# A change to a kernel

A Trainium2 kernel in raw Bass. Each change is traced through the code before it is run; then its result is given, and at the end why.

## The inputs

From the reference program:

~~~python
kernel_name = 'mk_seq_postln_d1_jaxref_r4_1a6f00'
~~~

The reference program's inputs, by name, type and shape:

~~~text
L0_attn_hidden_states: float32 [8, 512, 256]
L0_attn_Wq: float32 [256, 256]
L0_attn_Wk: float32 [256, 256]
L0_attn_fc1_w: float32 [16, 1]
L0_attn_fc1_b: float32 [16]
L0_attn_fc2_w: float32 [256, 16]
L0_attn_fc2_b: float32 [256]
L0_ffn_P_w: float32 [64, 256]
L0_ffn_U1: float32 [12, 64]
L0_ffn_U2: float32 [12, 64]
L0_ffn_U3: float32 [12, 64]
L0_ffn_W1: float32 [12, 256, 256]
L0_ffn_W2: float32 [12, 256, 256]
L0_ffn_b2: float32 [12, 256]
~~~

## The kernel

This version passes the check below. Parts that the changes do not touch are left out, as marked.

~~~python
from contextlib import ExitStack
import numpy as np
import concourse.bass as bass
from concourse import mybir
ALU = mybir.AluOpType
ACT = mybir.ActivationFunctionType
AX = mybir.AxisListType
ENGINE = mybir.EngineType
F32 = mybir.dt.float32
F16 = mybir.dt.float16
BF16 = mybir.dt.bfloat16
I32 = mybir.dt.int32
U32 = mybir.dt.uint32
P = 128
DIM = 256
NC = DIM // P
NSEQ, SEQ = 8, 512
TPS = SEQ // P
NT = NSEQ * TPS
INNER = 16
PAD = 32
NE = 12
NS = NE + 1
TOPK = 3
NR = 3
NM = 2
REC = 4
NREC = NE // TOPK
GROUPS = TPS * NM
EPS = 1e-5
# ... lines 31 to 34 left out
C_MASK = C_IDENT + P
C_TRI = C_MASK + P
C_PICK = C_TRI + GROUPS * NE
C_EVEC = C_PICK + GROUPS * NREC * REC
C_ONES = C_EVEC + 1
NCONST = C_ONES + 1
def shape_constants():
# ... lines 42 to 45 left out
    assert half == P
    c[:, C_COS:C_COS + SEQ] = np.cos(ang).T
    c[:, C_SIN:C_SIN + SEQ] = np.sin(ang).T
    c[:, C_IDENT:C_IDENT + P] = np.eye(P)
    q, k = np.arange(P)[:, None], np.arange(P)[None, :]
    c[:, C_MASK:C_MASK + P] = np.where(k > q, MASKED, 0.0)
    n = GROUPS * NE
    i, j = np.arange(n)[:, None], np.arange(n)[None, :]
# ... lines 54 to 63 stand in the diff
    return c
def build(nc, x, xT, wqkT, gate, fc2, p_w, uT, w1T, w2T, b2e, constb, constf, out):
    ctx = ExitStack()
    with ctx:
        def sb(name, shape, dt):
            return ctx.enter_context(nc.sbuf_tensor(name, shape, dt))
        def ps(name, shape, dt=F32):
            return ctx.enter_context(nc.psum_tensor(name, shape, dt))
        def sem(name):
            return ctx.enter_context(nc.semaphore(name))
        xs = sb("xs", [P, NT, DIM], F32)
        x1 = sb("x1", [P, TPS, DIM], F32)
        x1T = sb("x1T", [P, NT, 2, NC, P], F16)
        W = sb("W", [P, NM, NS, 2, NC * DIM], F16)
        xTb = sb("xTb", [P, 2, NC, SEQ], F32)
        wqk = sb("wqk", [P, NC, 4, P], F32)
# ... lines 80 to 86 stand in the diff
        uTs = sb("uTs", [64, NR * NE], F32)
        MT = sb("MT", [P, 2, NC, NR * NE], F16)
        MTf = sb("MTf", [P, NC, NR * NE], F32)
        qk = sb("qk", [P, 2, NC, SEQ], BF16)
        xcos = sb("xcos", [P, 2, NC, SEQ], BF16)
        xsin = sb("xsin", [P, 2, NC, SEQ], BF16)
        qkr = sb("qkr", [P, 2, NC, SEQ], BF16)
        expd = sb("expd", [P, 2, SEQ], BF16)
        o = sb("o", [P, 2, TPS], F32)
        hg = sb("hg", [P, TPS, PAD], F32)
        hgT = sb("hgT", [P, P], F32)
        stats = sb("stats", [P, TPS, 6], F32)
        mv = sb("mv", [P, TPS, 2], F32)
# ... lines 100 to 115 stand in the diff
        used = sb("used", [GROUPS * NE, 1], F32)
        usedb = sb("usedb", [GROUPS * NE, 1], BF16)
        rank = sb("rank", [GROUPS * NE, 1], F32)
        onehot = sb("onehot", [GROUPS * NE, GROUPS * NREC * REC], BF16)
        ids = sb("ids", [1, NT, NREC, NM, REC], I32)
        wtmp = sb("wtmp", [P, 2, NC * DIM], F32)
# ... lines 122 to 125 left out
        scale = sb("scale", [P, 3], F32)
        iscale = sb("iscale", [P, 3], F32)
        cscale = sb("cscale", [P, NR], F32)
        acc1 = sb("acc1", [P, 2, DIM], F32)
        hact = sb("hact", [P, 2, DIM], F32)
        hT = sb("hT", [P, 2, 2, NC, P], F16)
        st2 = sb("st2", [P, 2, 6], F32)
        mv2 = sb("mv2", [P, 2, 2], F32)
# ... lines 134 to 140 stand in the diff
        ld_w = sem("ld_w")
        proj_done = sem("proj_done")
        qk_copied = sem("qk_copied")
        rope_done = sem("rope_done")
        score_done = sem("score_done")
        exp_done = sem("exp_done")
# ... lines 147 to 157 stand in the diff
        z_done = sem("z_done")
        z_copied = sem("z_copied")
        ez_in = sem("ez_in")
        ez_done = sem("ez_done")
        mask_done = sem("mask_done")
        count_done = sem("count_done")
        used_done = sem("used_done")
        rank_done = sem("rank_done")
# ... lines 166 to 176 stand in the diff
        amaxa_done = sem("amaxa_done")
        scale_done = sem("scale_done")
# ... lines 179 to 184 stand in the diff
        pool_step = sem("pool_step")
        m1_done = sem("m1_done")
        m1_init = sem("m1_init")
        m1_free = sem("m1_free")
# ... lines 189 to 202 left out
        def const(col, n, rows=P):
            return cb[0:rows, col:col + n]
        def wait(eng, s, value):
            if not (isinstance(value, int) and value <= 0):
                eng.wait_ge(s, value)
        def hold(eng, s, value):
            eng.wait_ge(s, value)
# ... lines 210 to 220 stand in the diff
                step(t, t < NT, 1 <= t <= NT, t >= 2)
        def load_ids(engine, t):
            _, v = nc.values_load_multi_w_load_instructions(
                ids[0:1, t, 0, :, :].rearrange("p m r -> p (m r)"), engines=[engine], min_val=0, max_val=NE,
                skip_runtime_bounds_check_because="an id is a sum of one-hot entries times 1..12")
            return v[0:REC], v[REC:2 * REC]
        def further_groups(eng, engine, first, t, m, group):
# ... lines 228 to 242 left out
        def _(sp):
            def load_seq(b):
                wait(sp, proj_done, 4 * (b - 1) if not isinstance(b, int) or b > 1 else 0)
                parity = b % 2
                sp.dma_start(xTb[:, bass.ds(parity, 1), :, :].rearrange("p a c n -> p (a c) n"),
                             xT[bass.ds(b, 1), :, :, :].rearrange("a p c n -> p (a c) n")).then_inc(ld_seq, 16)
                sp.dma_start(xs[:, bass.ds(b * TPS, TPS), :],
                             x[bass.ds(b, 1), :, :, :].rearrange("a t p d -> p (a t) d")).then_inc(ld_seq, 16)
            load_seq(0)
            sp.dma_start(pws[:, :, :], p_w.rearrange("k (c p) -> k c p", c=NC)).then_inc(ld_const, 16)
            sp.dma_start(uTs[:, :], uT).then_inc(ld_const, 16)
            sp.dma_start(fc2s[:, :], fc2).then_inc(ld_const, 16)
            sp.dma_start(b2s[:, :], b2e).then_inc(ld_const, 16)
            sp.wait_ge(ld_seq, 32)
            load_seq(1)
            for m, w in ((0, w1T), (1, w2T)):
                sp.dma_start(Wf[:, m * NS + 1:(m + 1) * NS, :], w.rearrange("p e n -> p e n")).then_inc(ld_w, 16)
                sp.wait_ge(ld_w, 16 * (m + 1))
            with sp.Fori(2, NSEQ) as b:
                sp.wait_ge(ld_seq, 32 * b)
                load_seq(b)
            with sp.Fori(0, NT) as t:
                sp.wait_ge(y_done, t + 1)
                sp.dma_start(out[bass.ds(t, 1), :, :].rearrange("a p d -> p (a d)"),
                             xs[:, bass.ds(t, 1), :].rearrange("p a d -> p (a d)")).then_inc(stored, 16)
            sp.wait_ge(stored, 16 * NT)
        @block.gpsimd
        def _(pool):
            steps = [0]
            def link(ins):
                steps[0] += 1
                ins.then_inc(pool_step, 1)
                pool.wait_ge(pool_step, steps[0])
            pool.memset(minus_half[:, :], -0.5).then_inc(zero_done, 1)
            pool.memset(C[:, :, :, 0:1], 0.0).then_inc(zero_done, 1)
            pool.memset(C3[:, :, :], 0.0).then_inc(zero_done, 1)
# ... lines 279 to 295 stand in the diff
                    link(pool.tensor_copy(W[:, m, e, 0, :], tmp))
                    pool.tensor_tensor(W[:, m, e, 1, :], tmp, W[:, m, e, 0, :], ALU.subtract).then_inc(w_split, 1)
            base = steps[0]
            with pool.Fori(0, NT, 2) as t:
                for p in range(2):
                    hold(pool, mv2_done, t + p + 1)
                    pool.tensor_scalar(ve2[:, p:p + 1], mv2[:, p, 1:2], EPS, 0.0, ALU.add, ALU.add)\
                        .then_inc(pool_step, 1)
                    pool.wait_ge(pool_step, t + (base + p + 1))
                    pool.tensor_tensor(rstd2[:, p:p + 1], ve2[:, p:p + 1], minus_half[:, 0:1], ALU.pow)\
                        .then_inc(rstd2_done, 1)
        @block.scalar
        def _(act):
            act.dma_start(wqk[:, :, :, :], wqkT).then_inc(ld_const, 16)
# ... lines 310 to 349 stand in the diff
                if second:
                    act.wait_ge(hT_done, t)
                    act.activation(hT[:, 1 - p, 0, :, :].rearrange("p c n -> p (c n)"), bank[HT][:, 0:DIM], ACT.Copy,
                                   scale=ipow2[:, 0:1]).then_inc(hhi_done, 1)
                if first:
                    v, _ = load_ids(ENGINE.Activation, t)
                    act.wait_ge(m1_done, TOPK * t + 1)
                    b = MIX1[(TOPK * p) % 2]
                    act.activation(acc1[:, p, :], bank[b][:, 0:DIM], ACT.Copy,
                                   scale=C[:, t, 0, bass.ds(v[0], 1)])\
# ... lines 360 to 421 stand in the diff
                            pe.matmul(sc[:, 0:n], qkr[:, 0, c, t * P:(t + 1) * P], qkr[:, 1, c, 0:n],
# ... lines 423 to 457 stand in the diff
            mm.then_inc(M_done, 1)
            by_sequence(step)(pe)
            extras = pe.alloc_register("pe_extras")
            pe.reg_mov(extras, 0)
            def slot(where, lhs, m, e, s):
                k = 0
                for c in range(NC):
                    for hx, hw in ((0, 0), (0, 1), (1, 0)):
                        mm = pe.matmul(where[:, 0:DIM], lhs(hx, c),
# ... lines 467 to 469 left out
                mm.then_inc(s, 1)
# ... lines 471 to 480 left out
            def ffn(t, first, second, third):
# ... lines 482 to 493 left out
                if second:
                    pe.wait_ge(gelu_done, t)
                    pe.wait_ge(hlo_done, t)
                    for c in range(NC):
                        tr = pe.transpose(bank[HT][:, c * P:(c + 1) * P], hact[:, 1 - p, c * P:(c + 1) * P], identf[:, :])
                    tr.then_inc(hT_done, 1)
                if first:
                    v = loaded[t][0]
                    for j in range(TOPK):
                        if j < 2:
                            pe.wait_ge(m1_free, 2 * t + (j + 1))
                        else:
                            further(v, lambda hx, c: x1T[:, t, hx, c, :], 0, t)
# ... lines 507 to 513 stand in the diff
            def chain(s, per):
                count = [0, 0]
                def start(base):
                    count[0], count[1] = base, 0
                def link(ins, alone=False):
                    count[1] += 1
                    ins.then_inc(s, 1)
                    (hold if alone else wait)(*((dve, s, count[0] + count[1])))
                def end():
                    assert count[1] == per, count[1]
                return start, link, end
# ... lines 525 to 531 stand in the diff
                if not isinstance(b, int):
                    dve.wait_ge(score_done, TPS * b)
                cos = const(C_COS, SEQ).unsqueeze(1).to_broadcast([P, 4, SEQ])
                sin = const(C_SIN, SEQ).unsqueeze(1).to_broadcast([P, 4, SEQ])
                flat = [a[:, :, :, :].rearrange("p a c n -> p (a c) n") for a in (qk, xcos, xsin)]
                attn(dve.tensor_tensor(flat[1], flat[0], cos, ALU.mult))
                attn(dve.tensor_tensor(flat[2], flat[0], sin, ALU.mult))
# ... lines 539 to 580 stand in the diff
                        mx = dve.max(top8[:, g, :], zs[:, g, :])
                    route(mx, alone=True)
                    for g in range(n):
                        mi = dve.max_index(idx8[:, g, :], top8[:, g, :], zs[:, g, :])
                    route(mi)
                    dve.tensor_tensor(ez[:, :, :], zs[:, :, :], top8[:, :, 0:1].to_broadcast([P, n, NE]), ALU.subtract)\
                        .then_inc(ez_in, 1)
                    lanes = iota12[:, :].unsqueeze(1).to_broadcast([P, n, NE])
                    for j in range(TOPK):
# ... lines 590 to 636 stand in the diff
            for m in range(NM):
                dve.wait_ge(ld_w, 16 * (m + 1))
                dve.tensor_reduce(amax[:, m:m + 1], Wf[:, m * NS + 1:(m + 1) * NS, :], AX.XY, ALU.max,
# ... lines 640 to 642 left out
            setup(dve.tensor_scalar(pow2[:, :].bitcast(U32), amaxa[:, :].bitcast(U32), 0x7F800000, None,
                                    ALU.bitwise_and))
            setup(dve.reciprocal(ipow2[:, :], pow2[:, :]))
            setup(dve.tensor_scalar(scale[:, :], ipow2[:, :], 256.0, None, ALU.mult))
            setup(dve.tensor_scalar(iscale[:, :], pow2[:, :], 1.0 / 256.0, None, ALU.mult))
            setup(dve.memset(cscale[:, :], 1.0))
            setup(dve.tensor_copy(cscale[:, 0:1], iscale[:, 0:1]))
            setup(dve.tensor_tensor(cscale[:, 1:2], iscale[:, 1:2], pow2[:, 0:1], ALU.mult))
            dve.sem_inc(scale_done, 1)
            setup(dve.tensor_scalar(MTf[:, :, :], MTf[:, :, :], scale[:, 2:3], None, ALU.mult))
# ... lines 653 to 661 stand in the diff
                dve.scalar_tensor_tensor(sums, where[:, 0:DIM], C[:, t, m, bass.ds(e, 1)], sums, ALU.mult, ALU.add)\
                    .then_inc(s, 1)
            def further(first, sums, t, m):
# ... lines 665 to 674 left out
            def ffn(t, first, second, third):
# ... lines 676 to 678 left out
                if third:
                    u = t - 2
                    v = loaded.pop(u)[1]
                    sums = xs[:, u, :]
# ... lines 683 to 690 left out
                    dve.bn_stats(st2[:, p, :], sums).then_inc(dve_ffn, 1)
                    dve.wait_ge(dve_ffn, u + 1)
                    dve.bn_aggr(mv2[:, p, :], st2[:, p, :]).then_inc(mv2_done, 1)
                if second:
                    dve.wait_ge(hhi_done, t)
                    dve.scalar_tensor_tensor(hT[:, 1 - p, 1, :, :].rearrange("p c n -> p (c n)"), bank[HT][:, 0:DIM],
                                             ipow2[:, 0:1], hT[:, 1 - p, 0, :, :].rearrange("p c n -> p (c n)"),
                                             ALU.mult, ALU.subtract).then_inc(hlo_done, 1)
                if first:
                    v = loaded[t][0]
                    sums = acc1[:, p, :]
                    dve.wait_ge(m1_init, t + 1)
                    for j in (1, 2):
                        if j == 2:
                            dve.wait_ge(m1_free, 2 * t + 3)
                            further(v, sums, t, 0)
                        dve.wait_ge(m1_done, TOPK * t + (j + 1))
                        add_slot(sums, bank[MIX1[(TOPK * p + j) % 2]], t, 0, v[j], m1_free)
                if third:
                    dve.wait_ge(rstd2_done, u + 1)
                    dve.wait_ge(mv2_done, u + 1)
# ... lines 712 to 718 stand in the diff
    import ml_dtypes
    import concourse.bacc as _bacc
    from concourse import mybir as _mybir
# ... lines 722 to 731 stand in the diff
    b2e = np.zeros((P // PAD, PAD, DIM), np.float32)
    b2e[:, 1:NS] = a["L0_ffn_b2"]
    wqk = np.concatenate([a["L0_attn_Wq"], a["L0_attn_Wk"]]).T.reshape(NC, P, 4, P).transpose(1, 0, 2, 3)
    def experts(w):
        return w.transpose(2, 0, 1).reshape(NC, P, NE, DIM).transpose(1, 2, 0, 3).reshape(P, NE, NC * DIM)
    consts = np.zeros((P, P + NE), np.float32)
    consts[:, :P] = np.eye(P)
    consts[:, P:] = np.arange(NE)
    arrays = {
# ... lines 741 to 747 stand in the diff
        "w1T": experts(a["L0_ffn_W1"]),
        "w2T": experts(a["L0_ffn_W2"]),
        "b2e": b2e.reshape(P, DIM),
# ... lines 751 to 753 left out
    arrays = {"in_" + k: np.ascontiguousarray(v) for k, v in arrays.items()}
# ... lines 755 to 760 left out
~~~

## The check

Each version is built for the chip and then run in the instruction-level simulator with its race detector on. The run must end, and the outputs must be finite and agree with the reference within bounds. A version can fail by a data race, a semaphore race, a deadlock, NaN or inf, wrong values, a read of memory that it has not written, or a refusal by the build. The simulator fills memory that was never written with NaN and refuses most reads of bytes that still belong to an earlier tile.

## Change 1, to the kernel above

~~~diff
--- before.py
+++ after.py
@@ -54,10 +54,10 @@
     c[:n, C_TRI:C_TRI + n] = (i // NE == j // NE) & (i <= j)
     place = np.arange(NREC)[:, None] * TOPK + np.arange(REC)[None, :] + 1
     place[place > NE] = -1
-    pick = np.full((TPS, NM, NE, TPS, NREC, NM, REC), -1.0, np.float32)
+    pick = np.full((NM, TPS, NE, TPS, NREC, NM, REC), -1.0, np.float32)
     for t in range(TPS):
         for m in range(NM):
-            pick[t, m, :, t, :, m, :] = place
+            pick[m, t, :, t, :, m, :] = place
     c[:n, C_PICK:C_PICK + GROUPS * NREC * REC] = pick.reshape(n, -1)
     c[:n, C_EVEC] = np.arange(n) % NE + 1
     c[:, C_ONES] = 1
@@ -80,7 +80,7 @@
         cb = sb("cb", [P, NCONST], BF16)
         identf = sb("identf", [P, P], F32)
         iota12 = sb("iota12", [P, NE], F32)
-        gatew = sb("gatew", [P, 2, PAD], F32)
+        gatew = sb("gatew", [P, 2], F32)
         fc2s = sb("fc2s", [P, DIM], F32)
         b2s = sb("b2s", [P, DIM], F32)
         pws = sb("pws", [64, NC, P], F32)
@@ -100,16 +100,15 @@
         ve = sb("ve", [P, TPS], F32)
         rstd = sb("rstd", [P, TPS], F32)
         minus_half = sb("minus_half", [P, TPS], F32)
-        zs = sb("zs", [P, TPS * NR, NE], F32)
-        top8 = sb("top8", [P, TPS * NR, 8], F32)
-        idx8 = sb("idx8", [P, TPS * NR, 8], U32)
-        ez = sb("ez", [P, TPS * NR, NE], F32)
-        ez2 = sb("ez2", [P, TPS * NR, NE], F32)
-        picked = sb("picked", [P, 3, TPS * NR, NE], F32)
-        maskf = sb("maskf", [P, TPS * NR, NE], F32)
-        maskb = sb("maskb", [P, TPS, NM, NE], BF16)
-        esum = sb("esum", [P, TPS, NR], F32)
-        escale = sb("escale", [P, TPS, NR], F32)
+        zs = sb("zs", [P, NR * TPS, NE], F32)
+        top8 = sb("top8", [P, NR * TPS, 8], F32)
+        idx8 = sb("idx8", [P, NR * TPS, 8], U32)
+        ez = sb("ez", [P, NR * TPS, NE], F32)
+        ez2 = sb("ez2", [P, NR * TPS, NE], F32)
+        picked = sb("picked", [P, 3, NR * TPS, NE], BF16)
+        mask = sb("mask", [P, NR * TPS, NE], BF16)
+        esum = sb("esum", [P, NR, TPS], F32)
+        escale = sb("escale", [P, NR, TPS], F32)
         C = sb("C", [P, NT, NM, NS], F32)
         C3 = sb("C3", [P, TPS, PAD], F32)
         C3T = sb("C3T", [P, P], F32)
@@ -134,7 +133,9 @@
         ve2 = sb("ve2", [P, 2], F32)
         rstd2 = sb("rstd2", [P, 2], F32)
         bank = [ps(f"bank{i}", [P, 512]) for i in range(8)]
-        PROJ, SCORE, ROW, XPOSE, MISC = (0, 1), (2, 3), (4, 5), 6, 7
+        PROJ, SCORE, ROW, XPOSE, MISC = (0, 1), (2, 3), (4, 5), (6, 0), 7
+        HG, Z, C3S, COUNT, RANK, ID = 0, P, P + TPS * NR * NE, 400, 401, 0
+        assert C3S + P <= COUNT
         MIX1, MIX2, EXTRA, HT = (0, 1), (2, 3), (4, 5), 6
         ld_const = sem("ld_const")
         ld_seq = sem("ld_seq")
@@ -147,11 +148,14 @@
         hg_done = sem("hg_done")
         hgT_done = sem("hgT_done")
         hgT_copied = sem("hgT_copied")
-        row_done = sem("row_done")
-        row_free = sem("row_free")
+        fc_done = sem("fc_done")
+        fc_added = sem("fc_added")
+        bias_done = sem("bias_done")
+        bias_added = sem("bias_added")
         mv_done = sem("mv_done")
         rstd_done = sem("rstd_done")
         x1_done = sem("x1_done")
+        xs_copied = sem("xs_copied")
         x1T_done = sem("x1T_done")
         x1hi_done = sem("x1hi_done")
         x1lo_done = sem("x1lo_done")
@@ -166,11 +170,14 @@
         onehot_done = sem("onehot_done")
         id_done = sem("id_done")
         ids_done = sem("ids_done")
+        esum_done = sem("esum_done")
+        rank_masked = sem("rank_masked")
+        recip_done = sem("recip_done")
+        escale_done = sem("escale_done")
         C3_done = sem("C3_done")
         C3T_done = sem("C3T_done")
         C3T_copied = sem("C3T_copied")
         C_done = sem("C_done")
-        xres_done = sem("xres_done")
         M_done = sem("M_done")
         MT_done = sem("MT_done")
         amax_done = sem("amax_done")
@@ -179,6 +186,7 @@
         w_split = sem("w_split")
         zero_done = sem("zero_done")
         dve_attn = sem("dve_attn")
+        dve_norm = sem("dve_norm")
         dve_route = sem("dve_route")
         dve_setup = sem("dve_setup")
         dve_ffn = sem("dve_ffn")
@@ -210,11 +218,13 @@
             if not isinstance(value, int):
                 eng.sem_inc(held, 1)
         def by_sequence(step):
+            step(0, True, False, False)
+            step(1, True, True, False)
             def run(eng):
-                step(0, True, False)
-                with eng.Fori(1, NSEQ) as b:
-                    step(b, True, True)
-                step(NSEQ, False, True)
+                with eng.Fori(2, NSEQ) as i:
+                    step(i, True, True, True)
+                step(NSEQ, False, True, True)
+                step(NSEQ + 1, False, False, True)
             return run
         def by_tile(step):
             for t in range(NT + 2):
@@ -279,17 +289,21 @@
             for m in range(NM):
                 pool.memset(Wf[:, m * NS, :], 0.0).then_inc(zero_done, 1)
             pool.wait_ge(zero_done, 5)
+            def norm(s):
+                pool.wait_ge(mv_done, s + 1)
+                if s:
+                    pool.wait_ge(x1_done, 2 * s)
+                link(pool.tensor_scalar(ve[:, :], mv[:, :, 1], EPS, 0.0, ALU.add, ALU.add))
+                pool.tensor_tensor(rstd[:, :], ve[:, :], minus_half[:, :], ALU.pow).then_inc(rstd_done, 1)
+            norm(0)
             pool.wait_ge(amax_done, 3)
             pool.partition_all_reduce(amaxa[:, :], amax[:, :], P, bass.bass_isa.ReduceOp.max).then_inc(amaxa_done, 1)
             pool.wait_ge(scale_done, 1)
             pieces = [(m, e) for m in range(NM) for e in range(1, NS)]
             per = len(pieces) // NSEQ
             for s in range(NSEQ):
-                pool.wait_ge(mv_done, TPS * (s + 1))
                 if s:
-                    pool.wait_ge(x1_done, TPS * s)
-                link(pool.tensor_scalar(ve[:, :], mv[:, :, 1], EPS, 0.0, ALU.add, ALU.add))
-                pool.tensor_tensor(rstd[:, :], ve[:, :], minus_half[:, :], ALU.pow).then_inc(rstd_done, 1)
+                    norm(s)
                 for i, (m, e) in enumerate(pieces[s * per:(s + 1) * per]):
                     tmp = wtmp[:, i % 2, :]
                     link(pool.tensor_scalar(tmp, Wf[:, m * NS + e, :], scale[:, m:m + 1], 0.0, ALU.mult, ALU.add))
@@ -310,40 +324,42 @@
             act.dma_start(cb[:, :], constb).then_inc(ld_const, 16)
             act.dma_start(identf[:, :], constf[:, 0:P]).then_inc(ld_const, 16)
             act.dma_start(iota12[:, :], constf[:, P:P + NE]).then_inc(ld_const, 16)
-            act.dma_start(gatew[:, :, :], gate).then_inc(ld_const, 16)
-            def step(b, attend, route):
-                s = b - 1
-                if route:
-                    act.wait_ge(hgT_done, s + 1)
-                    act.activation(hgT[:, :], bank[MISC][:, 0:P], ACT.Copy).then_inc(hgT_copied, 1)
+            act.dma_start(gatew[:, :], gate).then_inc(ld_const, 16)
+            def step(i, attend, norm, route):
+                if norm:
+                    act.wait_ge(hgT_done, i)
+                    act.activation(hgT[:, :], bank[MISC][:, HG:HG + P], ACT.Relu, bias=gatew[:, 1:2],
+                                   scale=gatew[:, 0:1]).then_inc(hgT_copied, 1)
                 if attend:
-                    if not isinstance(b, int):
-                        act.wait_ge(rope_done, b)
+                    if norm:
+                        act.wait_ge(rope_done, i)
                     for g in range(4):
-                        act.wait_ge(proj_done, 4 * b + (g + 1))
+                        act.wait_ge(proj_done, 4 * i + (g + 1))
                         act.activation(qk[:, g // 2, g % 2, :], bank[PROJ[g % 2]][:, :], ACT.Copy)\
                             .then_inc(qk_copied, 1)
                 if route:
+                    act.wait_ge(ez_in, i - 1)
+                    act.activation(ez2[:, :, :], ez[:, :, :], ACT.Exp).then_inc(ez_done, 1)
+                if attend:
+                    parity = i % 2
+                    if norm:
+                        act.wait_ge(hg_done, i)
                     for t in range(TPS):
-                        act.wait_ge(x1T_done, TPS * s + (t + 1))
-                        act.activation(x1T[:, bass.ds(TPS * s + t, 1), 0, :, :].rearrange("p a c n -> p (a c n)"),
-                                       bank[XPOSE][:, 0:DIM], ACT.Copy).then_inc(x1hi_done, 1)
-                if attend:
-                    if isinstance(b, int):
-                        parity = b % 2
-                    else:
-                        parity = b % 2
-                        act.wait_ge(hg_done, b)
-                    for t in range(TPS):
-                        act.wait_ge(score_done, TPS * b + (t + 1))
+                        act.wait_ge(score_done, TPS * i + (t + 1))
                         n = (t + 1) * P
                         act.activation(expd[:, t % 2, 0:n], bank[SCORE[t % 2]][:, 0:n], ACT.Exp, scale=float(DIM) ** -0.5,
                                        accum_out=o[:, bass.ds(parity, 1), t]).then_inc(exp_done, 1)
+                if norm:
+                    for h in range(2):
+                        act.wait_ge(x1T_done, 2 * (i - 1) + (h + 1))
+                        act.activation(x1T[:, bass.ds(TPS * (i - 1) + 2 * h, 2), 0, :, :].rearrange("p t c n -> p t (c n)"),
+                                       bank[XPOSE[h]][:, :].rearrange("p (t n) -> p t n", t=2), ACT.Copy)\
+                            .then_inc(x1hi_done, 1)
+                    act.wait_ge(x1_done, 2 * i)
+                    act.activation(xs[:, bass.ds(TPS * (i - 1), TPS), :], x1[:, :, :], ACT.Copy).then_inc(xs_copied, 1)
                 if route:
-                    act.wait_ge(ez_in, s + 1)
-                    act.activation(ez2[:, :, :], ez[:, :, :], ACT.Exp).then_inc(ez_done, 1)
-                    act.wait_ge(C3T_done, s + 1)
-                    act.activation(C3T[:, :], bank[MISC][:, 0:P], ACT.Copy).then_inc(C3T_copied, 1)
+                    act.wait_ge(C3T_done, i - 1)
+                    act.activation(C3T[:, :], bank[MISC][:, C3S:C3S + P], ACT.Copy).then_inc(C3T_copied, 1)
             by_sequence(step)(act)
             def ffn(t, first, second, third):
                 p = t % 2
@@ -360,62 +376,80 @@
                         .then_inc(m1_init, 1)
                     act.wait_ge(m1_free, 2 * t + 4)
                     act.activation(hact[:, p, :], acc1[:, p, :], ACT.Gelu).then_inc(gelu_done, 1)
-            act.wait_ge(ids_done, NSEQ)
+            act.wait_ge(ids_done, NSEQ + 1)
             act.wait_ge(C_done, NSEQ)
             by_tile(ffn)
         @block.tensor
         def _(pe):
             pe.wait_ge(ld_const, 16 * 9)
             pe.wait_ge(ld_seq, 32)
-            def step(b, attend, route):
-                s = b - 1
+            def step(i, attend, norm, route):
+                a, s = i - 1, i - 2
                 def project(g):
                     if g == 0:
-                        pe.wait_ge(ld_seq, 32 * b + 32)
-                    if not (isinstance(b, int) and g < 2):
-                        pe.wait_ge(qk_copied, 4 * b + (g - 1))
+                        pe.wait_ge(ld_seq, 32 * i + 32)
+                        if route:
+                            pe.wait_ge(x1lo_done, 2 * (s + 1))
+                    if norm or g >= 2:
+                        pe.wait_ge(qk_copied, 4 * i + (g - 1))
                     for c in range(NC):
                         mm = pe.matmul(bank[PROJ[g % 2]][:, :], wqk[:, c, g, :],
-                                       xTb[:, bass.ds(b % 2, 1), c, :].rearrange("p a n -> p (a n)"),
+                                       xTb[:, bass.ds(i % 2, 1), c, :].rearrange("p a n -> p (a n)"),
                                        start=(c == 0), stop=(c == NC - 1))
                     mm.then_inc(proj_done, 1)
-                def rows(n, lhsT, rhs, t):
-                    pe.wait_ge(row_free, n + 1)
-                    lo, hi = PAD * t, PAD * (t + 1)
-                    pe.matmul(bank[ROW[t % 2]][:, 0:DIM], lhsT[lo:hi, :], rhs[lo:hi, :],
-                              start=True, stop=True).then_inc(row_done, 1)
+                def rows(n, lhsT, rhs, done):
+                    for t in range(TPS):
+                        lo, hi = PAD * t, PAD * (t + 1)
+                        if t >= 2:
+                            pe.wait_ge(done, TPS * n + (t - 1))
+                        pe.matmul(bank[ROW[t % 2]][:, t // 2 * DIM:(t // 2 + 1) * DIM], lhsT[lo:hi, :], rhs[lo:hi, :],
+                                  start=True, stop=True).then_inc(done, 1)
+                if norm:
+                    pe.wait_ge(hg_done, a + 1)
+                    if attend and route or not attend:
+                        pe.wait_ge(ids_done, a)
+                    pe.transpose(bank[MISC][:, HG:HG + P], hg[:, :, :].rearrange("p t n -> p (t n)"), identf[:, :])\
+                        .then_inc(hgT_done, 1)
                 if route:
-                    pe.wait_ge(hg_done, s + 1)
-                    pe.wait_ge(C3T_copied, s + 1)
-                    pe.transpose(bank[MISC][:, 0:P], hg[:, :, :].rearrange("p t n -> p (t n)"), identf[:, :])\
-                        .then_inc(hgT_done, 1)
+                    pe.wait_ge(MT_done, 1)
+                    pe.wait_ge(x1lo_done, 2 * (s + 1))
+                    for t in range(TPS):
+                        zr = bank[MISC][:, Z + t * NR * NE:Z + (t + 1) * NR * NE]
+                        k = 0
+                        for c in range(NC):
+                            for hx, hm in ((0, 0), (0, 1), (1, 0)):
+                                mm = pe.matmul(zr, x1T[:, bass.ds(TPS * s + t, 1), hx, c, :].rearrange("p a n -> p (a n)"),
+                                               MT[:, hm, c, :], start=(k == 0), stop=(k == 5))
+                                k += 1
+                    mm.then_inc(z_done, 1)
                 if attend:
                     project(0)
-                if route:
-                    pe.wait_ge(hgT_copied, s + 1)
-                    for t in (0, 1):
-                        rows(2 * TPS * s + t, hgT, fc2s, t)
+                if norm:
+                    pe.wait_ge(hgT_copied, a + 1)
+                    pe.wait_ge(bias_added, 2 * a + 2)
+                    rows(a, hgT, fc2s, fc_done)
                 if attend:
                     project(1)
+                    project(2)
+                n = GROUPS * NE
                 if route:
-                    for t in (2, 3):
-                        rows(2 * TPS * s + t, hgT, fc2s, t)
+                    pe.wait_ge(mask_done, s + 1)
+                    pe.matmul(bank[MISC][0:n, COUNT:COUNT + 1], mask[:, 0:GROUPS, :].rearrange("p g e -> p (g e)"),
+                              const(C_ONES, 1), start=True, stop=True).then_inc(count_done, 1)
                 if attend:
-                    project(2)
                     project(3)
                 if route:
+                    pe.wait_ge(used_done, s + 1)
+                    pe.matmul(bank[MISC][0:n, RANK:RANK + 1], const(C_TRI, n, n), usedb[:, :], start=True, stop=True)\
+                        .then_inc(rank_done, 1)
+                    pe.wait_ge(onehot_done, s + 1)
+                    pe.matmul(bank[MISC][0:1, ID:ID + P], const(C_EVEC, 1, n), onehot[:, :], start=True, stop=True)\
+                        .then_inc(id_done, 1)
+                if attend:
+                    pe.wait_ge(rope_done, i + 1)
                     for t in range(TPS):
-                        pe.wait_ge(x1_done, TPS * s + (t + 1))
-                        pe.wait_ge(x1lo_done, TPS * s + (t + 1))
-                        for c in range(NC):
-                            tr = pe.transpose(bank[XPOSE][:, c * P:(c + 1) * P],
-                                              x1[:, t, c * P:(c + 1) * P], identf[:, :])
-                        tr.then_inc(x1T_done, 1)
-                if attend:
-                    pe.wait_ge(rope_done, b + 1)
-                    for t in range(TPS):
-                        if not (isinstance(b, int) and t < 2):
-                            pe.wait_ge(exp_done, TPS * b + (t - 1))
+                        if norm or t >= 2:
+                            pe.wait_ge(exp_done, TPS * i + (t - 1))
                         n = (t + 1) * P
                         sc = bank[SCORE[t % 2]]
                         for c in range(NC):
@@ -423,35 +457,23 @@
                                       start=(c == 0), stop=False, skip_group_check=True)
                         pe.matmul(sc[:, t * P:n], const(C_IDENT, P), const(C_MASK, P),
                                   start=False, stop=True, skip_group_check=True).then_inc(score_done, 1)
+                if norm:
+                    for h in range(2):
+                        pe.wait_ge(x1_done, 2 * a + (h + 1))
+                        if h and attend:
+                            pe.wait_ge(qk_copied, 4 * i + 3)
+                        for t in range(2):
+                            for c in range(NC):
+                                tr = pe.transpose(bank[XPOSE[h]][:, t * DIM + c * P:t * DIM + (c + 1) * P],
+                                                  x1[:, 2 * h + t, c * P:(c + 1) * P], identf[:, :])
+                        tr.then_inc(x1T_done, 1)
                 if route:
-                    pe.wait_ge(MT_done, 1)
-                    pe.wait_ge(x1lo_done, TPS * s + (TPS + 1))
-                    for t in range(TPS):
-                        zr = bank[MISC][:, 128 + t * NR * NE:128 + (t + 1) * NR * NE]
-                        k = 0
-                        for c in range(NC):
-                            for hx, hm in ((0, 0), (0, 1), (1, 0)):
-                                mm = pe.matmul(zr, x1T[:, bass.ds(TPS * s + t, 1), hx, c, :].rearrange("p a n -> p (a n)"),
-                                               MT[:, hm, c, :], start=(k == 0), stop=(k == 5))
-                                k += 1
-                    mm.then_inc(z_done, 1)
-                    n = GROUPS * NE
-                    pe.wait_ge(mask_done, s + 1)
-                    pe.matmul(bank[MISC][0:n, 0:1], maskb[:, :, :, :].rearrange("p t m e -> p (t m e)"),
-                              const(C_ONES, 1), start=True, stop=True).then_inc(count_done, 1)
-                    pe.wait_ge(used_done, s + 1)
-                    pe.matmul(bank[MISC][0:n, 0:1], const(C_TRI, n, n), usedb[:, :], start=True, stop=True)\
-                        .then_inc(rank_done, 1)
-                    pe.wait_ge(onehot_done, s + 1)
-                    pe.matmul(bank[MISC][0:1, 0:P], const(C_EVEC, 1, n), onehot[:, :], start=True, stop=True)\
-                        .then_inc(id_done, 1)
-                    pe.wait_ge(ids_done, s + 1)
                     pe.wait_ge(C3_done, s + 1)
-                    pe.transpose(bank[MISC][:, 0:P], C3[:, :, :].rearrange("p t n -> p (t n)"), identf[:, :])\
+                    pe.transpose(bank[MISC][:, C3S:C3S + P], C3[:, :, :].rearrange("p t n -> p (t n)"), identf[:, :])\
                         .then_inc(C3T_done, 1)
-                    pe.wait_ge(C3T_copied, s + 2)
-                    for t in range(TPS):
-                        rows(2 * TPS * s + (TPS + t), C3T, b2s, t)
+                    pe.wait_ge(C3T_copied, s + 1)
+                    pe.wait_ge(fc_added, 2 * (s + 2) if norm else 2 * NSEQ)
+                    rows(s, C3T, b2s, bias_done)
             for c in range(NC):
                 mm = pe.matmul(bank[MISC][:, c * NR * NE:(c + 1) * NR * NE], pws[:, c, :], uTs[:, :],
                                start=True, stop=True)
@@ -507,7 +529,7 @@
                             pe.wait_ge(m1_init, t + 1)
                         slot(bank[MIX1[(TOPK * p + j) % 2]], lambda hx, c: x1T[:, t, hx, c, :], 0, v[j], m1_done)
             pe.wait_ge(w_split, NM * NE)
-            pe.wait_ge(row_free, 2 * TPS * NSEQ + 2)
+            pe.wait_ge(bias_added, 2 * NSEQ + 4)
             by_tile(ffn)
         @block.vector
         def _(dve):
@@ -525,7 +547,8 @@
             setup_start, setup, _ = chain(dve_setup, 0)
             setup_start(0)
             attn_start, attn, attn_end = chain(dve_attn, 2)
-            route_start, route, route_end = chain(dve_route, 18)
+            norm_start, norm_link, norm_end = chain(dve_norm, 1)
+            route_start, route, route_end = chain(dve_route, 6)
             def rope(b):
                 attn_start(2 * b)
                 dve.wait_ge(qk_copied, 4 * b + 4)
@@ -539,42 +562,25 @@
                 dve.tensor_tensor(qkr[:, :, 0, :], xcos[:, :, 0, :], xsin[:, :, 1, :], ALU.subtract)
                 dve.tensor_tensor(qkr[:, :, 1, :], xcos[:, :, 1, :], xsin[:, :, 0, :], ALU.add).then_inc(rope_done, 1)
                 attn_end()
-            def step(b, attend, do_route):
-                s = b - 1
+            def row_add(i, done, added):
+                for h in range(2):
+                    tiles = xs[:, bass.ds(TPS * i, TPS), :].rearrange("p (u v) d -> p v u d", v=2)[:, h, :, :]
+                    dve.wait_ge(done, TPS * i + (h + 3))
+                    dve.tensor_tensor(tiles, bank[ROW[h]][:, :].rearrange("p (u d) -> p u d", u=2), tiles, ALU.add)\
+                        .then_inc(added, 1)
+            def step(i, attend, norm, do_route):
+                a, s = i - 1, i - 2
+                n, m = NR * TPS, GROUPS * NE
+                if norm:
+                    norm_start(a)
+                    dve.wait_ge(exp_done, TPS * i)
+                    dve.tensor_copy(hg[:, :, :], o[:, bass.ds((i + 1) % 2, 1), :].rearrange("p a t -> p (a t)")
+                                    .unsqueeze(2).to_broadcast([P, TPS, PAD])).then_inc(hg_done, 1)
                 if do_route:
-                    route_start(18 * s)
-                    dve.wait_ge(exp_done, TPS * b)
-                    sums = o[:, bass.ds((b + 1) % 2, 1), :].rearrange("p a t -> p (a t)")\
-                        .unsqueeze(2).to_broadcast([P, TPS, PAD])
-                    w, bias = (gatew[:, i, :].unsqueeze(1).to_broadcast([P, TPS, PAD]) for i in (0, 1))
-                    route(dve.tensor_tensor(hg[:, :, :], sums, w, ALU.mult))
-                    route(dve.tensor_tensor(hg[:, :, :], hg[:, :, :], bias, ALU.add))
-                    dve.tensor_scalar(hg[:, :, :], hg[:, :, :], 0.0, None, ALU.max).then_inc(hg_done, 1)
-                    for t in range(TPS):
-                        xt = xs[:, bass.ds(TPS * s + t, 1), :].rearrange("p a d -> p (a d)")
-                        dve.wait_ge(row_done, 2 * TPS * s + (t + 1))
-                        dve.tensor_tensor(xt, bank[ROW[t % 2]][:, 0:DIM], xt, ALU.add).then_inc(row_free, 1)
-                        hold(dve, row_free, 2 * TPS * s + (t + 3))
-                        route(dve.bn_stats(stats[:, t, :], xt), alone=True)
-                        dve.bn_aggr(mv[:, t, :], stats[:, t, :]).then_inc(mv_done, 1)
-                if attend:
-                    rope(b)
-                if do_route:
-                    dve.wait_ge(mv_done, TPS * s + TPS)
-                    dve.wait_ge(rstd_done, s + 1)
-                    for t in range(TPS):
-                        xt = xs[:, bass.ds(TPS * s + t, 1), :].rearrange("p a d -> p (a d)")
-                        dve.tensor_scalar(x1[:, t, :], xt, mv[:, t, 0:1], rstd[:, t:t + 1], ALU.subtract, ALU.mult)\
-                            .then_inc(x1_done, 1)
-                    for t in range(TPS):
-                        dve.wait_ge(x1hi_done, TPS * s + (t + 1))
-                        tile = x1T[:, bass.ds(TPS * s + t, 1), :, :, :]
-                        dve.tensor_tensor(tile[:, :, 1, :, :].rearrange("p a c n -> p (a c n)"), bank[XPOSE][:, 0:DIM],
-                                          tile[:, :, 0, :, :].rearrange("p a c n -> p (a c n)"), ALU.subtract)\
-                            .then_inc(x1lo_done, 1)
-                    n = TPS * NR
+                    route_start(6 * s)
                     dve.wait_ge(z_done, s + 1)
-                    dve.tensor_scalar(zs[:, :, :].rearrange("p g e -> p (g e)"), bank[MISC][:, 128:128 + n * NE],
+                    dve.tensor_scalar(zs[:, :, :].rearrange("p (r t) e -> p t r e", r=NR),
+                                      bank[MISC][:, Z:Z + n * NE].rearrange("p (t r e) -> p t r e", t=TPS, r=NR),
                                       iscale[:, 2:3], None, ALU.mult).then_inc(z_copied, 1)
                     hold(dve, z_copied, s + 1)
                     for g in range(n):
@@ -590,47 +596,82 @@
                         pick = dve.tensor_tensor(picked[:, j, :, :], lanes, idx8[:, :, j:j + 1].to_broadcast([P, n, NE]),
                                                  ALU.is_equal)
                     route(pick)
-                    route(dve.tensor_tensor(maskf[:, :, :], picked[:, 0, :, :], picked[:, 1, :, :], ALU.add))
-                    route(dve.tensor_tensor(maskf[:, :, :], maskf[:, :, :], picked[:, 2, :, :], ALU.add))
-                    dve.tensor_copy(maskb[:, :, :, :], maskf[:, :, :].rearrange("p (t r) e -> p t r e", t=TPS)[:, :, 0:NM, :])\
-                        .then_inc(mask_done, 1)
-                    m = GROUPS * NE
+                    route(dve.tensor_tensor(mask[:, :, :], picked[:, 0, :, :], picked[:, 1, :, :], ALU.add))
+                    dve.tensor_tensor(mask[:, :, :], mask[:, :, :], picked[:, 2, :, :], ALU.add).then_inc(mask_done, 1)
+                if norm:
+                    row_add(a, fc_done, fc_added)
+                    hold(dve, fc_added, 2 * (a + 1))
+                    for t in range(TPS):
+                        xt = xs[:, bass.ds(TPS * a + t, 1), :].rearrange("p a d -> p (a d)")
+                        st = dve.bn_stats(stats[:, t, :], xt)
+                    norm_link(st, alone=True)
+                    for t in range(TPS):
+                        ag = dve.bn_aggr(mv[:, t, :], stats[:, t, :])
+                    ag.then_inc(mv_done, 1)
+                    norm_end()
+                if do_route:
                     dve.wait_ge(count_done, s + 1)
-                    route(dve.tensor_scalar(used[:, :], bank[MISC][0:m, 0:1], 1.0, None, ALU.min))
+                    route(dve.tensor_scalar(used[:, :], bank[MISC][0:m, COUNT:COUNT + 1], 1.0, None, ALU.min))
                     dve.tensor_copy(usedb[:, :], used[:, :]).then_inc(used_done, 1)
+                    dve.wait_ge(ez_done, s + 1)
+                    dve.wait_ge(mask_done, s + 1)
+                    route(dve.tensor_tensor(ez2[:, :, :], ez2[:, :, :], mask[:, :, :], ALU.mult))
+                    dve.tensor_reduce(esum[:, :, :].rearrange("p r t -> p (r t)"), ez2[:, :, :], AX.X, ALU.add)\
+                        .then_inc(esum_done, 1)
                     dve.wait_ge(rank_done, s + 1)
-                    route(dve.tensor_tensor(rank[:, :], bank[MISC][0:m, 0:1], used[:, :], ALU.mult))
+                    dve.tensor_tensor(rank[:, :], bank[MISC][0:m, RANK:RANK + 1], used[:, :], ALU.mult)\
+                        .then_inc(rank_masked, 1)
+                    dve.wait_ge(esum_done, s + 1)
+                    dve.reciprocal(esum[:, :, :], esum[:, :, :]).then_inc(recip_done, 1)
+                    dve.wait_ge(rank_masked, s + 1)
                     dve.tensor_scalar(onehot[:, :], const(C_PICK, GROUPS * NREC * REC, m), rank[:, 0:1], None,
                                       ALU.is_equal).then_inc(onehot_done, 1)
-                    dve.wait_ge(ez_done, s + 1)
-                    route(dve.tensor_tensor(ez2[:, :, :], ez2[:, :, :], maskf[:, :, :], ALU.mult))
-                    route(dve.tensor_reduce(esum[:, :, :].rearrange("p t r -> p (t r)"), ez2[:, :, :], AX.X, ALU.add))
-                    route(dve.reciprocal(esum[:, :, :], esum[:, :, :]))
-                    route(dve.tensor_tensor(escale[:, :, :], esum[:, :, :],
-                                            cscale[:, :].unsqueeze(1).to_broadcast([P, TPS, NR]), ALU.mult))
-                    route(dve.tensor_tensor(ez[:, :, :], ez2[:, :, :],
-                                            escale[:, :, :].rearrange("p t r -> p (t r)").unsqueeze(2)
-                                            .to_broadcast([P, n, NE]), ALU.mult))
-                    weights = ez[:, :, :].rearrange("p (t r) e -> p t r e", t=TPS)
-                    dve.tensor_copy(C3[:, :, 1:NS], weights[:, :, NM, :]).then_inc(C3_done, 1)
+                    dve.wait_ge(recip_done, s + 1)
+                    dve.tensor_tensor(escale[:, :, :], esum[:, :, :], cscale[:, :].unsqueeze(2).to_broadcast([P, NR, TPS]),
+                                      ALU.mult).then_inc(escale_done, 1)
+                if attend:
+                    rope(i)
+                if norm:
+                    dve.wait_ge(rstd_done, a + 1)
+                    if do_route:
+                        dve.wait_ge(xs_copied, a)
+                    for t in range(TPS):
+                        xt = xs[:, bass.ds(TPS * a + t, 1), :].rearrange("p a d -> p (a d)")
+                        x1t = dve.tensor_scalar(x1[:, t, :], xt, mv[:, t, 0:1], rstd[:, t:t + 1], ALU.subtract, ALU.mult)
+                        if t % 2:
+                            x1t.then_inc(x1_done, 1)
+                if do_route:
+                    dve.wait_ge(escale_done, s + 1)
+                    weights = ez2[:, :, :].rearrange("p (r t) e -> p t r e", r=NR)
+                    scales = escale[:, :, :].rearrange("p r t -> p t r").unsqueeze(3).to_broadcast([P, TPS, NR, NE])
+                    dve.tensor_tensor(C3[:, :, 1:NS], weights[:, :, NM, :], scales[:, :, NM, :], ALU.mult)\
+                        .then_inc(C3_done, 1)
+                    for k in range(NM):
+                        ck = dve.tensor_tensor(C[:, bass.ds(TPS * s, TPS), k, 1:NS], weights[:, :, k, :],
+                                               scales[:, :, k, :], ALU.mult)
+                    ck.then_inc(C_done, 1)
                     dve.wait_ge(id_done, s + 1)
                     dve.tensor_copy(ids[0:1, bass.ds(TPS * s, TPS), :, :, :].rearrange("p t g m r -> p (t g m r)"),
-                                    bank[MISC][0:1, 0:P]).then_inc(ids_done, 1)
-                    dve.tensor_copy(C[:, bass.ds(TPS * s, TPS), :, 1:NS], weights[:, :, 0:NM, :]).then_inc(C_done, 1)
-                    for t in range(TPS):
-                        xt = xs[:, bass.ds(TPS * s + t, 1), :].rearrange("p a d -> p (a d)")
-                        dve.wait_ge(row_done, 2 * TPS * s + (TPS + t + 1))
-                        dve.tensor_tensor(xt, bank[ROW[t % 2]][:, 0:DIM], x1[:, t, :], ALU.add).then_inc(row_free, 1)
+                                    bank[MISC][0:1, ID:ID + P]).then_inc(ids_done, 1)
+                if norm:
+                    for h in range(2):
+                        dve.wait_ge(x1hi_done, 2 * a + (h + 1))
+                        tiles = x1T[:, bass.ds(TPS * a + 2 * h, 2), :, :, :].rearrange("p t l c n -> p t l (c n)")
+                        dve.tensor_tensor(tiles[:, :, 1, :], bank[XPOSE[h]][:, :].rearrange("p (t n) -> p t n", t=2),
+                                          tiles[:, :, 0, :], ALU.subtract).then_inc(x1lo_done, 1)
+                if do_route:
+                    dve.wait_ge(xs_copied, s + 1)
+                    row_add(s, bias_done, bias_added)
                     route_end()
-            dve.sem_inc(row_free, 2)
+            dve.sem_inc(bias_added, 4)
+            dve.sem_inc(ids_done, 1)
             dve.sem_inc(m1_free, 2)
             dve.sem_inc(m2_free, 2)
             dve.sem_inc(ex_free, 1)
-            dve.sem_inc(x1lo_done, 1)
             dve.sem_inc(hlo_done, 1)
-            dve.sem_inc(C3T_copied, 1)
             dve.wait_ge(ld_const, 16 * 9)
-            step(0, True, False)
+            step(0, True, False, False)
+            step(1, True, True, False)
             dve.wait_ge(M_done, 1)
             setup(dve.tensor_copy(MTf[:, :, :].rearrange("p c n -> p (c n)"), bank[MISC][:, 0:NC * NR * NE]))
             dve.tensor_reduce(amax[:, 2:3], MTf[:, :, :], AX.XY, ALU.max, apply_absolute_value=True).then_inc(amax_done, 1)
@@ -653,9 +694,10 @@
             setup(dve.tensor_copy(MT[:, 0, :, :], MTf[:, :, :]))
             dve.tensor_tensor(MT[:, 1, :, :], MTf[:, :, :], MT[:, 0, :, :], ALU.subtract).then_inc(MT_done, 1)
             dve.wait_ge(zero_done, 5)
-            with dve.Fori(1, NSEQ) as b:
-                step(b, True, True)
-            step(NSEQ, False, True)
+            with dve.Fori(2, NSEQ) as i:
+                step(i, True, True, True)
+            step(NSEQ, False, True, True)
+            step(NSEQ + 1, False, False, True)
             extras = dve.alloc_register("dve_extras")
             dve.reg_mov(extras, 0)
             def add_slot(sums, where, t, m, e, s):
@@ -712,7 +754,7 @@
                     dve.tensor_scalar(xs[:, u, :], xs[:, u, :], mv2[:, p, 0:1], rstd2[:, p:p + 1], ALU.subtract, ALU.mult)\
                         .then_inc(y_done, 1)
             dve.wait_ge(C_done, NSEQ)
-            dve.wait_ge(row_free, 2 * TPS * NSEQ + 2)
+            dve.wait_ge(bias_added, 2 * NSEQ + 4)
             by_tile(ffn)
 _OUT = (NSEQ, SEQ, DIM)
 def kernel(**inputs):
@@ -722,10 +764,10 @@
     from concourse.bass_utils import run_bass_kernel_spmd as _run
     a = {k: np.asarray(v) for k, v in inputs.items()}
     x = a["L0_attn_hidden_states"]
-    gate = np.zeros((2, PAD), np.float32)
-    gate[0, :INNER] = a["L0_attn_fc1_w"][:, 0]
-    gate[1, :INNER] = a["L0_attn_fc1_b"]
-    gate[1, INNER] = 1
+    gate = np.zeros((P // PAD, PAD, 2), np.float32)
+    gate[:, :INNER, 0] = a["L0_attn_fc1_w"][:, 0]
+    gate[:, :INNER, 1] = a["L0_attn_fc1_b"]
+    gate[:, INNER, 1] = 1
     fc2 = np.zeros((P // PAD, PAD, DIM), np.float32)
     fc2[:, :INNER] = a["L0_attn_fc2_w"].T
     fc2[:, INNER] = a["L0_attn_fc2_b"]
@@ -741,7 +783,7 @@
         "x": x.reshape(NSEQ, TPS, P, DIM),
         "xT": x.reshape(NSEQ, SEQ, NC, P).transpose(0, 3, 2, 1),
         "wqkT": wqk,
-        "gate": np.broadcast_to(gate, (P, 2, PAD)),
+        "gate": gate.reshape(P, 2),
         "fc2": fc2.reshape(P, DIM),
         "p_w": a["L0_ffn_P_w"],
         "uT": np.concatenate([a["L0_ffn_U1"], a["L0_ffn_U2"], a["L0_ffn_U3"]]).T,
~~~

### Trace

1. Diff inventory, in order.
- `pick` becomes `(NM, TPS, NE, ...)`, and its columns are unchanged.
- `gatew` shrinks to `[P, 2]`.
- Routing tiles are regrouped to `NR * TPS`. `maskf`/`maskb` become one BF16 `mask`.
- `XPOSE` becomes `(6, 0)`. Bank 7 gets offsets HG 0, Z 128, C3S 272, COUNT 400, RANK 401, ID 0.
- `row_done`/`row_free` split into `fc_*` and `bias_*`. Several new semaphores and the `dve_norm` chain appear.
- `by_sequence` becomes a three-stage pipeline: attend i, norm i-1, route i-2. Steps 0 and 1 are peeled.
- Pool gets `norm(s)`, with `norm(0)` ahead of the scale work.
- ACT does Relu with scale and bias, batched x1T copies, and x1→xs.
- PE reorders z, count, rank, id, transposes and rows.
- DVE is restaged. Its `step(1, True, True, False)` now stands before the read of M.
- The host `gate` array becomes `[P, 2]`.

2. Constants and gate. C3S = 128 + 4·3·12 = 272, its end is 400, and the assert holds. `mask[:, 0:GROUPS, :]` takes groups r·4+t for r = 0, 1, matching `pick[m, t, ...]`. `hg` now holds raw sums broadcast over PAD. Its transpose has partition t·32+k, and `gatew` carries weight and bias at that partition, so Relu(scale·in+bias) gives the old gate. Row 16 has weight 0 and bias 1, hence 1. This closes.

3. ROW banks. Do two row tiles meet in one bank? Tiles t=0 and t=2 share bank 4. `if t >= 2: pe.wait_ge(done, TPS * n + (t - 1))` makes t=2 wait for count 1 and t=3 for count 2. DVE waits for 4i+3 before bank 4 and 4i+4 before bank 5. For reuse, fc rows wait `bias_added, 2 * a + 2`. With the initial 4, that means 2(a-1) real adds, which is all of sequence a-2. Bias rows wait `fc_added` 2(s+2), which is sequence a = s+1. The final wait is 2·8+4 = 20. Closed.

4. Bank 0 as XPOSE[1]. The h=1 transposes wait `qk_copied, 4 * i + 3`, so ACT has read project(2). The next project(0) waits `x1lo_done, 2 * (s + 1)`. At i=2 that is 2, both halves of a=0. Closed, and bank 6 is covered by the same x1lo wait.

5. SBUF hand-offs. DVE overwrites `x1` after `xs_copied, a`. PE's earlier transposes finished before the `x1hi_done` that DVE had already awaited. ACT rewrites `xs` after `x1_done, 2 * i`, when DVE has finished reading it for x1. The bias add waits `xs_copied, s + 1`. `rstd` is rewritten only after `x1_done, 2 * s`. `hgT` is rewritten after a new hgT_done, which follows an hg_done that DVE issues only after the previous fc_done waits. Closed.

6. Deadlock, middle trip i=3. PE: hg transpose, z for s=1, project 0, rows, projects 1 and 2, count, project 3, rank, id, scores, x1 transposes, C3T. DVE: hg, z copy, mask, row_add, used, ez2, rank, onehot, rope, x1, C3, ids. `mask_done` needs only z. Project(3) needs ACT's copy of group 1. `ez_in` is given early, and ACT's Exp follows its four qk copies. Rope needs all four copies, and scores follow it. No cycle is visible. The last step, i=9, has only route, and `fc_added` is asked for 2·NSEQ = 16, which is reached.

7. Pool. `norm(0)` waits `mv_done` 1, which DVE gives in step(1). DVE then waits `rstd_done` 1. Pool has only its own memsets before that, since `zero_done` 5 is its own five increments. `amax_done` 3 comes later on DVE. No cycle.

8. Bank 7 across engines. At i=2 PE transposes hg into columns 0..127 and then writes z into 128..271. ACT may be reading the former: PE waits `hgT_copied` only before `rows`. Likewise C3T waits only `C3_done`, while DVE's `ids` copy from columns 0..127 may still run (the old `ids_done, s + 1` wait before it is gone). The bytes are disjoint, but the Trainium skill's PSUM page says different engines in the same bank and quadrant collide even at disjoint columns. This stays open as a possible conflict. It depends on overlap in time and on whether the detector works by bank.

9. Who else uses bank 7? Before `by_sequence(step)(pe)`, PE writes M with `bank[MISC][:, c * NR * NE:(c + 1) * NR * NE]`, columns 0..71, and increments `M_done`. The reader is DVE: `setup(dve.tensor_copy(MTf..., bank[MISC][:, 0:NC * NR * NE]))`. Is anything written to columns 0..71 in between? DVE now runs step(0) and step(1) first. DVE's step(1) has norm, so it writes `hg` and increments `hg_done` to 1.

10. PE at i=1, a=0: `pe.wait_ge(hg_done, a + 1)` is met. The guard `if attend and route or not attend` is True and False, or False, so no `ids_done` wait is emitted. PE then transposes hg into `bank[MISC][:, HG:HG + P]`, columns 0..127. That covers all of M. No PE wait on DVE's M read precedes it. The old order had `hg_done` produced only after DVE had copied M; the restaging removed that order.

11. Could DVE still read first? No. DVE's step(1) contains `row_add(a, fc_done, fc_added)`, waiting `fc_done` 3. PE's rows need `hgT_copied` 1, which needs `hgT_done` 1, so the transpose has landed before DVE leaves step(1). The overwrite is certain and semaphore-ordered, so it is not an unordered access at these bytes. MTf receives transposed softmax denominators in place of P_w·U.

12. Consequence. The values are finite positive sums, so amax, pow2 and scale are finite. `MT` feeds every z matmul, so logits, chosen experts and weights are wrong for all eight sequences. Exp arguments are at most 0 and the picked maximum contributes 1, so the reciprocal stays finite. No NaN arises. `iscale[:, 2:3]` only undoes the scaling of the wrong matrix.

13. Ranking. The lost M is certain on every schedule, has definite ordering, and spoils routing throughout. The bank-7 overlaps of step 8 are possible, and would show as a race if the detector works by bank and the accesses coincide. The forecast is finite but wrong values, with a bank conflict as the main alternative.

Verdict before the run: it gives wrong values (chance of passing: 4 in 100).

### Result

The version failed with a data race.

~~~text
PsumBankConflict: PSUM bank conflict (core 0): Activation READ(bank7) and the earlier PE WRITE(bank7) both use PSUM bank 7, partitions 0-31, and nothing orders them: the earlier instruction is PE instruction #61 and engine Activation is only synchronized with PE instructions through #56.
Prior Instruction I-1540 :  PE Matmult out=[dt.float32@bank7_set+128:[[512, 128], [1, 36]]] in=[dt.float16@MT_set+108:[[144, 128], [1, 36]], dt.float16@x1T_set:R[PE_tmp_1537][[16384, 128], [1, 128]]] start_tensor_calc=False stop_tensor_calc=False tile_size=(128, 128) tile_position=(0, 0) 
Current Instruction I-374 : ACT Activation wait:S[hgT_done]>=R[Activation_Activation_run_fori_368_i_snap_371] out=[dt.float32@hgT_set:[[128, 128], [1, 128]]] in=[dt.float32@bank7_set:[[512, 128], [1, 128]], dt.float32@gatew_set+1:[[2, 128], [1, 1]], dt.float32@gatew_set:[[2, 128], [1, 1]], 0] func=ActivationFunctionType.Relu  update:S[hgT_copied]++1
~~~

## Trying a fix

Step 8 found this: Activation's hgT READ is unordered with PE z matmul #61 (I-1540, `bank7_set+128`) on bank 7; it knows PE only through #56. Z must wait on `hgT_copied`, C3T on `ids_done`. Steps 9 to 11 give the lost M; its copy must precede `step(1, ...)`.

~~~diff
--- before.py
+++ after.py
@@ -412,4 +412,6 @@
                         .then_inc(hgT_done, 1)
                 if route:
+                    if norm:
+                        pe.wait_ge(hgT_copied, a + 1)
                     pe.wait_ge(MT_done, 1)
                     pe.wait_ge(x1lo_done, 2 * (s + 1))
@@ -470,4 +472,5 @@
                 if route:
                     pe.wait_ge(C3_done, s + 1)
+                    pe.wait_ge(ids_done, s + 2)
                     pe.transpose(bank[MISC][:, C3S:C3S + P], C3[:, :, :].rearrange("p t n -> p (t n)"), identf[:, :])\
                         .then_inc(C3T_done, 1)
@@ -672,7 +675,7 @@
             dve.wait_ge(ld_const, 16 * 9)
             step(0, True, False, False)
-            step(1, True, True, False)
             dve.wait_ge(M_done, 1)
             setup(dve.tensor_copy(MTf[:, :, :].rearrange("p c n -> p (c n)"), bank[MISC][:, 0:NC * NR * NE]))
+            step(1, True, True, False)
             dve.tensor_reduce(amax[:, 2:3], MTf[:, :, :], AX.XY, ALU.max, apply_absolute_value=True).then_inc(amax_done, 1)
             for m in range(NM):
~~~

ACT reads hgT before its other work, so the z wait should not block. `ids_done` starts at 1, hence s + 2; DVE needs only the earlier id matmul to reach it. M is copied before the first `hg_done`. Count, rank and id already alternate with DVE reads. No cycle appears in steps 1, 2, 8 or 9. A hidden race elsewhere in the restaged pipeline or a numeric slip remains the main risk. Chance of passing: 80 in 100.

The patched version passed the check.

The run confirms the three hunks together; none was tested alone, and the patched version was not run on a chip. They cure the fault. Z and `project(0)` behind it lose their overlap with ACT's `hgT` read, and C3T its overlap with the `ids` copy. Z could instead follow `rows`, which was not run. "DVE needs only the earlier id matmul" holds from `C3_done` on, which PE already awaits: the waits of `rope(i)` and those on `rstd_done` and `xs_copied` stand before it.

## Why change 1 failed

The deciding rule comes from the message and the Trainium skill's PSUM page: ordering is needed per bank and partition quadrant, so disjoint columns do not help. The earlier kernel put z after the fc rows, hence after `hgT_copied`, and the C3 transpose after `ids_done, s + 1`.

For M, a buffer's reader must finish before its next writer: DVE formerly copied M before the first `hg_done`.

On a chip, an overlap in time raises PSUM_COLLISION and mostly corrupts the read, by that page. Whether these two overlap is not run.

The trace in hindsight. Step 13 went wrong. Step 8 found the exact pair ("PE waits `hgT_copied` only before `rows`") and cited the bank rule, but left it "open as a possible conflict" that "depends on overlap in time". The check asks for order, not overlap. The ranking also compared certainty rather than which fault is met first: the conflict stands in the first loop trip, i = 2, while wrong values are judged on outputs at the end.

Steps 9 to 11 hold on the code. Their wrong-value outcome is not run, since the conflict stopped the simulator. The patched version lacks it, because DVE copies M before `step(1, True, True, False)`. Step 8's second pair, the C3 transpose against DVE's `ids` copy, was likely a further conflict; the patched version puts `pe.wait_ge(ids_done, s + 2)` before that transpose, the 2 allowing for the initial `dve.sem_inc(ids_done, 1)`.

To carry over. When a reordering lets several products share a PSUM bank at different columns, check that semaphores order, directly or through a chain, every two accesses by different engines to that bank and quadrant, whichever of them reads or writes. Treat a missing order as a failure of this check, whatever the timing.
